# Start-up overlapped with the first counting half, and the gathered bags served two features late instead of one

A Trainium2 kernel in raw Bass, reviewed for correctness before it was run.

## The reference

~~~python
import numpy as np
import jax
import jax.numpy as jnp
def _softmax(x, axis=-1):
    return jax.nn.softmax(x, axis=axis)
def _gelu(x):
    return jax.nn.gelu(x, approximate=True)
def _silu(x):
    return jax.nn.silu(x)
def _sigmoid(x):
    return jax.nn.sigmoid(x)
def _layernorm(x, axis=-1, eps=1e-05):
    m = jnp.mean(x, axis=axis, keepdims=True)
    v = jnp.var(x, axis=axis, keepdims=True)
    return (x - m) / jnp.sqrt(v + eps)
def _scatter_add(tgt, idx, src, axis=0):
    return tgt.at[idx].add(src)
def _segment_sum(src, seg, n):
    return jax.ops.segment_sum(src, seg, n)
kernel_name = 'mk_rec_standalone_d1_rec_r8_12985b'
def setup_inputs(seed: int=0):
    np.random.seed(seed)
    _w = jnp.asarray
    def _rec_inputs():
        import jax
        import jax.numpy as jnp
        _rk = jax.random.key(seed)
        r_ids = jax.random.randint(jax.random.fold_in(_rk, 1), (512, 32, 20), 0, 12500, jnp.int32)
        r_lengths = jax.random.randint(jax.random.fold_in(_rk, 2), (512, 32), 0, 21, jnp.int32)
        return (r_ids, r_lengths)
    r_ids, r_lengths = _rec_inputs()
    def _L0_rec_setup():
        import jax, jax.numpy as jnp
        import numpy as np
        B, F, V, L, E = (512, 32, 12500, 20, 64)
        key = jax.random.key(seed)
        k1, k2, k3 = jax.random.split(key, 3)
        ids = jax.random.randint(k1, (B, F, L), 0, V, dtype=jnp.int64)
        lengths = jax.random.randint(k2, (B, F), 0, L + 1, dtype=jnp.int64)
        tables = jax.random.normal(k3, (F, V, E), dtype=jnp.float32) * 0.02
        return {'ids': ids, 'lengths': lengths, 'tables': tables}
    _L0_rec_all = _L0_rec_setup()
    _L0_rec_in = {k: v for k, v in _L0_rec_all.items() if k in ('tables',)}
    del _L0_rec_all
    return {'r_ids': r_ids, 'r_lengths': r_lengths, 'L0_rec_tables': _L0_rec_in['tables']}
def reference(r_ids, r_lengths, L0_rec_tables):
    import jax
    import jax.numpy as jnp
    def _L0_rec_ref(ids, lengths, tables):
        import jax, jax.numpy as jnp
        import numpy as np
        B, F, V, L, E = (512, 32, 12500, 20, 64)
        F_, V_, E_ = tables.shape
        Bq, _, L_ = ids.shape
        flat = tables.reshape(F_ * V_, E_)
        offs = jnp.arange(F_, dtype=ids.dtype)[None, :, None] * V_
        emb = flat[ids + offs]
        mask = (jnp.arange(L_) < lengths[..., None]).astype(emb.dtype)
        pooled = jnp.einsum('bfle,bfl->bfe', emb, mask)
        out = pooled.reshape(Bq, F_ * E_)
        return jnp.nan_to_num(out)
    y = _L0_rec_ref(r_ids, r_lengths, L0_rec_tables)
    return y
_drawn_inputs = setup_inputs
def setup_inputs(seed=0):
    import zlib
    import numpy as np
    out = dict(_drawn_inputs(seed))
    spreads = {}
    factors = {}
    for name, (base, spread) in spreads.items():
        noise = np.random.default_rng([zlib.crc32(name.encode()), seed]).standard_normal(out[name].shape)
        drawn = base * np.exp(spread * noise) if base else spread * noise
        out[name] = jnp.asarray(drawn.astype(out[name].dtype))
    for name, factor in factors.items():
        out[name] = (out[name] * factor).astype(out[name].dtype)
    return out
~~~

## The kernel before

This version passed the check below.

~~~python
from contextlib import ExitStack
import concourse.bass as bass
from concourse import mybir
P = 128
M = 15
TRIO = 3
GROUP = 2 * TRIO
SETS = 3
PARTS = 3
CHUNKS = 7
PER_CHUNK = 6
LAG = 3
SLOW = 2
BUFFERS = 4
FIFTH = (0, 2, 1, 3, 4)
UP = (True, True, False, False, True)
BUFFER = (0, 1, 0, 2, 3)
SLOTS = len(BUFFER)
NEXT = ((2, 0), (1, 1), (0, 1), (3, 1), (4, 1))
SKIP = 1 << 22
DMA_SCRATCH = 15 * 1024
FMAX = 3.4028234663852886e38
MAGIC = 12582912.0
ALU = mybir.AluOpType
ACT = mybir.ActivationFunctionType
F32 = mybir.dt.float32
F16 = mybir.dt.float16
BF16 = mybir.dt.bfloat16
I32 = mybir.dt.int32
U8 = mybir.dt.uint8
AX_X = mybir.AxisListType.X
def geometry(B, V):
    J = -(-V // P)
    HALF = B // 2
    return J, HALF, 1 + CHUNKS * PER_CHUNK
def build_embedding_bag(nc, ids, lengths, tables, lookup_ids, lookup_lengths, lookup_place, ramps, triangle,
                        out_counted, out_gathered):
    B, F, L = ids.shape
    _, V, E = tables.shape
    J, HALF, GROUPS = geometry(B, V)
    G = F - M
    BLOCKS = B // P
    TILES = BLOCKS * G
    RANKS = TILES * P
    RECORD = L + 1
    WIDE = J * TRIO
    JC = J // CHUNKS
    CE = JC * E
    PADDED = GROUPS * GROUP
    N = M * 2 * GROUPS
    FULL, EXTRA = TILES // SLOTS, TILES % SLOTS
    TAKES = [FULL + (1 if k < EXTRA else 0) for k in range(SLOTS)]
    by_fifth = sorted(range(SLOTS), key=lambda k: FIFTH[k])
    FIRST = [sum(TAKES[m] for m in by_fifth[:FIFTH[k]]) for k in range(SLOTS)]
    COLUMN = [sum(TAKES[:k]) for k in range(SLOTS)]
    assert 0 < EXTRA and M - 2 <= FULL <= M and J % CHUNKS == 0 and PADDED >= HALF
    assert TRIO * L <= 64 and WIDE <= 512 and HALF == 2 * P and 2 * PARTS * E <= 512
    assert (M - 1) * V + J * P <= F * V and F * V + SKIP < 1 << 24
    table_rows = tables.rearrange("f v e -> (f v) e")
    sorted_records = nc.dram_tensor("sorted_records", (RANKS, RECORD), I32, kind="Internal").ap()
    counted_rows = out_counted.rearrange("(m p) n -> p m n", p=P)
    with ExitStack() as ctx:
        def sb(name, shape, dt):
            return ctx.enter_context(nc.sbuf_tensor(name, shape, dt))
        def psum(name, shape, dt):
            return ctx.enter_context(nc.psum_tensor(name, shape, dt))
        def sem(name):
            return ctx.enter_context(nc.semaphore(name))
        counts = [sb(f"counts{h}", [P, J, PADDED], BF16) for h in range(2)]
        table = sb("table", [P, PARTS, J * E], F32)
        onehot_p = sb("onehot_p", [P, PER_CHUNK // 2 + 1, P, 2], BF16)
        onehot_j = sb("onehot_j", [P, PER_CHUNK + 1, WIDE], BF16)
        ramp = sb("ramp", [P, 2 * P + WIDE], F16)
        place = sb("place", [P, 2], F32)
        p_of = sb("p_of", [P, N], U8)
        p_now = sb("p_now", [P, 2, GROUPS], F16)
        j_of = sb("j_of", [P, N], F16)
        pooled = sb("pooled", [P, BLOCKS * E], F32)
        row_now = sb("row_now", [P, BUFFERS, RECORD], I32)
        rows = sb("rows", [P, BUFFERS, L * E], F32)
        summed = sb("summed", [P, SLOTS * E], F32)
        place_summed = sb("place_summed", [P, SLOTS], I32)
        gathered = sb("gathered", [P, SLOTS * E], F32)
        place_now = sb("place_now", [P, SLOTS], I32)
        depth = sb("depth", [P, TILES], I32)
        arrival = sb("arrival", [P, TILES], I32)
        zero = sb("zero", [P, 1], F32)
        is_nan = sb("is_nan", [P, max(BLOCKS, SLOTS) * E], U8)
        rank = summed[:].bitcast(I32)[:, 0:TILES]
        scratch = counts[1][:].rearrange("p a b -> p (a b)").bitcast(I32)
        at = [0]
        def piece(n, dt=I32):
            at[0] += n
            v = scratch[:, at[0] - n:at[0]]
            return v if dt == I32 else v.bitcast(dt)
        look_id, look_len = piece(N), piece(N)
        work_a, work_b = piece(N, F32), piece(N, F32)
        id_tile = piece(TILES * L).rearrange("p (k n) -> p k n", k=BLOCKS)
        len_tile = piece(TILES)
        first_row = piece(G * L).rearrange("p (f l) -> p f l", l=L)
        position = piece(G * L).rearrange("p (f l) -> p f l", l=L)
        masked = piece(G * L).rearrange("p (f l) -> p f l", l=L)
        value = piece(L + 1)
        last_rank = piece(TILES)
        length = piece(TILES, F32)
        has = piece((L + 1) * TILES, F32)
        until = piece((L + 1) * TILES, F32)
        before = piece(L + 1, F32)
        shift = piece(L + 1, F32)
        below = piece(L + 1, F32)
        rank_f, depth_f, arrival_f = piece(TILES, F32), piece(TILES, F32), piece(TILES, F32)
        halves = piece(P + L + 1).bitcast(F16)
        tri, has_sum, before_h = halves[:, 0:2 * P], halves[:, 2 * P:2 * P + L + 1], halves[:, 2 * P + L + 1:2 * (P + L + 1)]
        record_words = rows[:].rearrange("p s n -> p (s n)").bitcast(I32)[:, (BUFFERS * L * E - TILES * RECORD):]
        records = record_words.rearrange("p (t w) -> p t w", w=RECORD)
        pairs = [psum(f"pairs{s}", [P, 2, 512], F32) for s in range(SETS)]
        sums = [psum(f"sums{h}", [P, 512], F32) for h in range(2)]
        ramps_in = sem("ramps_in")
        lookups_in = sem("lookups_in")
        gather_ids_in = sem("gather_ids_in")
        iotas_done = sem("iotas_done")
        prepared = sem("prepared")
        table_in = [sem(f"table_in{c}") for c in range(CHUNKS)]
        table_landed = sem("table_landed")
        rest_done = sem("rest_done")
        parts_ready = sem("parts_ready")
        table_used = sem("table_used")
        onehots_ready = sem("onehots_ready")
        counted = sem("counted")
        counts_saved = sem("counts_saved")
        sums_done = sem("sums_done")
        sums_read = sem("sums_read")
        p_now_ready = sem("p_now_ready")
        clean_step = sem("clean_step")
        waited = sem("waited")
        pooled_ready = sem("pooled_ready")
        pooled_stored = sem("pooled_stored")
        pooled_free = sem("pooled_free")
        lengths_in = sem("lengths_in")
        length_counts = sem("length_counts")
        ranked = sem("ranked")
        records_ready = sem("records_ready")
        records_out = sem("records_out")
        records_gone = sem("records_gone")
        first_rows_in = sem("first_rows_in")
        depths_ready = sem("depths_ready")
        buffer_zeroed = [sem(f"buffer_zeroed{s}") for s in range(SLOTS)]
        row_now_in = [sem(f"row_now_in{s}") for s in range(SLOTS)]
        gathered_free = sem("gathered_free")
        fill_begun = sem("fill_begun")
        rows_in = [sem(f"rows_in{s}") for s in range(SLOTS)]
        added = sem("added")
        gathered_ready = sem("gathered_ready")
        gathered_stored = sem("gathered_stored")
        def group(f, h, c, i):
            return f * (2 * GROUPS) + c * PER_CHUNK + (h * GROUPS + i + 1)
        def buffer_p(i):
            return (0, 0) if i < 0 else (1 + i // 2, i % 2)
        def pair(h, i):
            return pairs[(h + i + 1) % SETS]
        def tile(b, k):
            return FIRST[k] + b if UP[k] else FIRST[k] + TAKES[k] - 1 - b
        def first_in_buffer(k):
            return BUFFER.index(BUFFER[k]) == k
        def known(n, below):
            return isinstance(n, int) and n < below
        block = ctx.enter_context(nc.Block())
        @block.sync
        def _(sp):
            sp.dma_start(look_id, lookup_ids).then_inc(lookups_in, 16)
            sp.dma_start(look_len, lookup_lengths).then_inc(lookups_in, 16)
            sp.dma_start(ramp[:], ramps).then_inc(ramps_in, 16)
            sp.dma_start(place[:], lookup_place).then_inc(ramps_in, 16)
            sp.sem_inc(pooled_free, 1)
            def load(f, c):
                src = table_rows[bass.ds(f * V, J * P), :].rearrange("(p j) e -> p (j e)", j=J)
                sp.dma_start(table[:, 0, c * CE:(c + 1) * CE], src[:, c * CE:(c + 1) * CE]).then_inc(table_in[c], 16)
            def report(f, c):
                sp.wait_ge(table_in[c], f * 16 + 16)
                sp.sem_inc(table_landed, 1)
            def store(f):
                sp.wait_ge(pooled_ready, f + 1)
                sp.dma_start(counted_rows[:, :, bass.ds(f * E, E)],
                             pooled[:].rearrange("p (m e) -> p m e", e=E)).then_inc(pooled_stored, 16)
                sp.wait_ge(pooled_stored, f * 16 + 16)
                sp.sem_inc(pooled_free, 1)
            for c in range(CHUNKS):
                load(0, c)
            for c in range(CHUNKS):
                report(0, c)
            with sp.Fori(1, M) as f:
                for c in range(CHUNKS):
                    if c < CHUNKS - 1:
                        sp.wait_ge(table_used, (f - 1) * (CHUNKS - 1) + (c + 1))
                    else:
                        sp.wait_ge(sums_done, 2 * f)
                    load(f, c)
                    if c:
                        report(f, c - 1)
                report(f, CHUNKS - 1)
                store(f - 1)
            store(M - 1)
        @block.gpsimd
        def _(pool):
            for out, pattern, base, by in (
                (value, [[1, L + 1]], 0, 0),
                (first_row, [[V, G], [0, L]], M * V, 0),
                (position, [[0, G], [1, L]], 0, 0),
                (records[:, :, L], [[P, TILES]], 0, 1),
            ) + tuple(
                (last_rank[:, COLUMN[k]:COLUMN[k] + TAKES[k]], [[P if UP[k] else -P, TAKES[k]]], tile(0, k) * P + P - 1, 0)
                for k in range(SLOTS)
            ):
                nc.gpsimd.iota(out, pattern=pattern, base=base, channel_multiplier=by).then_inc(iotas_done, 1)
            last_row = pool.to_reg(F * V - 1)
            pool.sem_inc(gathered_free, 1)
            pool.wait_ge(records_ready, 1)
            for t in range(TILES):
                nc.gpsimd.indirect_dma_start(
                    out=sorted_records, out_offset=bass.IndirectOffsetOnAxis(ap=rank[:, t:t + 1], axis=0),
                    in_=records[:, t, :], in_offset=None).then_inc(records_out, 16)
            pool.wait_ge(records_out, 16 * TILES)
            for k in range(SLOTS):
                if first_in_buffer(k):
                    nc.gpsimd.dma_start(row_now[:, BUFFER[k], :],
                                        sorted_records[tile(0, k) * P:(tile(0, k) + 1) * P, :]).then_inc(first_rows_in, 16)
            nc.gpsimd.memset(record_words, 0).then_inc(records_gone, 1)
            pool.wait_ge(records_gone, 1)
            pool.wait_ge(depths_ready, 1)
            pool.wait_ge(first_rows_in, 16 * BUFFERS)
            def gather(b, k):
                pool.wait_ge(buffer_zeroed[k], b + 1)
                refills = b if first_in_buffer(k) else b + 1
                if not known(refills, 1):
                    pool.wait_ge(row_now_in[k], refills * 16)
                pool.sem_inc(fill_begun, 1)
                n = pool.value_load(depth[0:1, bass.ds(b + COLUMN[k], 1)], min_val=1, max_val=L)
                with ExitStack() as deeper:
                    for l in range(L):
                        if l:
                            deeper.enter_context(pool.If(n > l))
                        nc.gpsimd.indirect_dma_start(
                            out=rows[:, BUFFER[k], l * E:(l + 1) * E], out_offset=None, in_=table_rows,
                            in_offset=bass.IndirectOffsetOnAxis(ap=row_now[:, BUFFER[k], l:l + 1], axis=0),
                            bounds_check=last_row, oob_is_err=False).then_inc(rows_in[k], 16)
            def put(b, slots):
                pool.wait_ge(gathered_ready, b + 1)
                pool.sem_inc(fill_begun, 1)
                for k in range(slots):
                    nc.gpsimd.indirect_dma_start(
                        out=out_gathered, out_offset=bass.IndirectOffsetOnAxis(ap=place_now[:, k:k + 1], axis=0),
                        in_=gathered[:, k * E:(k + 1) * E], in_offset=None).then_inc(gathered_stored, 16)
            def free_gathered(b):
                pool.wait_ge(gathered_stored, (b + 1) * (16 * SLOTS))
                pool.sem_inc(gathered_free, 1)
            def batch(b, slots, first=False):
                for k in range(slots):
                    if k == 2 and not first:
                        put(b - 1, SLOTS)
                    if k == 4 and not first:
                        free_gathered(b - 1)
                    gather(b, k)
                if not first and slots < 3:
                    put(b - 1, SLOTS)
                if not first and slots < SLOTS:
                    free_gathered(b - 1)
            batch(0, SLOTS, first=True)
            with pool.Fori(1, FULL) as b:
                batch(b, SLOTS)
            batch(FULL, EXTRA)
            put(FULL, EXTRA)
            pool.wait_ge(gathered_stored, 16 * TILES)
        @block.scalar
        def _(act):
            act.dma_start(len_tile.rearrange("p (k f) -> p k f", k=BLOCKS),
                          lengths[:, M:F].rearrange("(k p) f -> p k f", p=P)).then_inc(lengths_in, 16)
            act.dma_start(tri, triangle).then_inc(lengths_in, 16)
            act.dma_start(id_tile, ids[:, M:F, :].rearrange("(k p) f l -> p k (f l)", p=P)).then_inc(gather_ids_in, 16)
            def save_counts(f, h, c, i):
                g = PER_CHUNK * c + (i + 1)
                act.wait_ge(counted, group(f, h, c, i) + 1)
                dst = counts[h][:, :, bass.ds(g * GROUP, GROUP)].rearrange("p j (t b) -> p t j b", t=2)
                src = pair(h, i)[:, :, 0:WIDE].rearrange("p t (j b) -> p t j b", b=TRIO)
                nc.scalar.activation(dst, src, ACT.Copy).then_inc(counts_saved, 1)
            def refill(b, k):
                act.wait_ge(added, b * SLOTS + (k + 1))
                n, later = NEXT[k]
                act.dma_start(row_now[:, BUFFER[k], :],
                              sorted_records[bass.ds(tile(b + later, n) * P, P), :]).then_inc(row_now_in[n], 16)
                nc.scalar.activation(rows[:, BUFFER[k], :], zero[:].to_broadcast([P, L * E]),
                                     ACT.Copy).then_inc(buffer_zeroed[n], 1)
            def feature(f, served):
                for h in range(2):
                    save_counts(f, h, 0, -1)
                    turns = {0: ((0, 2), (2, CHUNKS)), 1: ((0, 1), (1, CHUNKS - SLOW + 1), (CHUNKS - SLOW + 1, CHUNKS))}[h]
                    slots = {0: ((0,), ()), 1: ((1,), (2,), (3, 4))}[h]
                    for (lo, hi), ks in zip(turns, slots):
                        with act.Fori(lo, hi) as c:
                            for i in range(PER_CHUNK):
                                save_counts(f, h, c, i)
                        for k in ks:
                            if served and (not isinstance(f, int) or refilled(f - 1, k)):
                                refill(f - 1, k)
            def refilled(b, k):
                n, later = NEXT[k]
                return b < TAKES[k] and b + later < TAKES[n]
            feature(0, False)
            with act.Fori(1, min(M, FULL)) as f:
                feature(f, True)
            for f in range(min(M, FULL), M):
                feature(f, True)
            for b in range(M - 1, FULL + 1):
                for k in range(SLOTS):
                    if refilled(b, k):
                        refill(b, k)
        @block.tensor
        def _(pe):
            def count(f, h, c, i):
                n = group(f, h, c, i)
                pe.wait_ge(onehots_ready, n + 1)
                free = n - (SETS - 2 if h == 0 and c == 0 and i < 1 else SETS - 1)
                if not known(free, 1):
                    pe.wait_ge(counts_saved, free)
                k, x = buffer_p(i)
                for t in range(2):
                    last = nc.tensor.matmul(pair(h, i)[:, t, 0:WIDE], onehot_p[64 * t:64 * t + 64, k, :, x],
                                            onehot_j[64 * t:64 * t + 64, i + 1, :], start=True, stop=True)
                last.then_inc(counted, 1)
            parts = table[:].bitcast(BF16).rearrange("p t (j e x) -> p t j e x", e=E, x=2)
            def multiply(h, j0, j1):
                for j in range(j0, j1):
                    for k in range(HALF // P):
                        last = nc.tensor.matmul(sums[h][:, k * PARTS * E:(k + 1) * PARTS * E],
                                                counts[h][:, j, k * P:(k + 1) * P], parts[:, :, j, :, 1],
                                                start=(j == 0 and k == 0), stop=(j == J - 1), skip_group_check=True)
                if j1 == J:
                    last.then_inc(sums_done, 1)
                elif h == 1 and j1 % JC == 0:
                    last.then_inc(table_used, 1)
            def phase(f, h, with_counts=True, with_products=True):
                if with_counts:
                    count(f, h, 0, -1)
                if with_products:
                    pe.wait_ge(counts_saved, group(f, h, 0, -1))
                    free = 2 * f + (h - 1)
                    if not known(free, 1):
                        pe.wait_ge(sums_read, free)
                for c in range(CHUNKS):
                    for i in range(PER_CHUNK):
                        if with_counts:
                            count(f, h, c, i)
                        if with_products:
                            if h == 1 and i == 0:
                                pe.wait_ge(parts_ready, f * CHUNKS + (c + 1))
                            multiply(1 - h, c * JC + i * JC // PER_CHUNK, c * JC + (i + 1) * JC // PER_CHUNK)
            pe.wait_ge(length_counts, 1)
            at_rank = pairs[0][:, 0, 0:L + 1]
            nc.tensor.matmul(at_rank, tri[:, 0:P], has_sum, start=True, stop=False)
            nc.tensor.matmul(at_rank, tri[:, P:2 * P], before_h, start=False, stop=True)
            nc.tensor.matmul(pairs[0][:, 1, 0:L + 1], tri[:, P:2 * P], before_h, start=True, stop=True).then_inc(ranked, 1)
            phase(0, 0, with_products=False)
            phase(0, 1)
            with pe.Fori(1, M) as f:
                for h in range(2):
                    phase(f, h)
            phase(M, 0, with_counts=False)
        @block.vector
        def _(dve):
            done = [0]
            def step(ins):
                done[0] += 1
                ins.then_inc(prepared, 1)
                dve.wait_ge(prepared, done[0])
            def rows_of_block(k):
                idx = records[:, k * G:(k + 1) * G, 0:L]
                lens = len_tile[:, k * G:(k + 1) * G].unsqueeze(2).to_broadcast([P, G, L])
                nc.vector.tensor_tensor(masked, position, lens, ALU.is_ge)
                step(nc.vector.tensor_tensor(idx, id_tile[:, k, :].rearrange("p (f l) -> p f l", l=L), first_row, ALU.add))
                step(nc.vector.scalar_tensor_tensor(out=idx, in0=masked, scalar=float(SKIP), in1=idx,
                                                    op0=ALU.mult, op1=ALU.add))
            def by_value(x):
                return x.rearrange("p (v t) -> p v t", t=TILES)
            def over_tiles(x):
                return x.unsqueeze(2).to_broadcast([P, L + 1, TILES])
            def count_lengths():
                step(nc.vector.tensor_scalar(length, len_tile, 0.0, float(L), ALU.max, ALU.min))
                step(nc.vector.tensor_tensor(by_value(has), length.unsqueeze(1).to_broadcast([P, L + 1, TILES]),
                                             over_tiles(value), ALU.is_equal))
                step(nc.vector.tensor_tensor_scan(until, has, has, 0.0, ALU.add, ALU.max))
                ends = by_value(until)[:, :, TILES - 1]
                nc.vector.memset(before[:, 0:1], 0.0)
                step(nc.vector.tensor_copy(before[:, 1:L + 1], ends[:, 0:L]))
                nc.vector.tensor_copy(before_h, before)
                nc.vector.tensor_tensor(has_sum, ends, before, ALU.subtract).then_inc(length_counts, 1)
            def rank_bags():
                dve.wait_ge(ranked, 1)
                step(nc.vector.scalar_tensor_tensor(out=shift, in0=pairs[0][:, 0, 0:L + 1], scalar=-1.0, in1=before,
                                                    op0=ALU.add, op1=ALU.subtract))
                nc.vector.tensor_copy(below, pairs[0][:, 1, 0:L + 1])
                step(nc.vector.tensor_tensor(by_value(until), by_value(until), over_tiles(shift), ALU.add))
                step(nc.vector.tensor_tensor(until, until, has, ALU.mult))
                step(nc.vector.tensor_reduce(out=rank_f, in_=until.rearrange("p (v t) -> p t v", t=TILES),
                                             axis=AX_X, op=ALU.add))
                nc.vector.tensor_copy(rank, rank_f).then_inc(records_ready, 1)
            def find_depths():
                fits = has[:, 0:TILES * L].rearrange("p (t l) -> p t l", l=L)
                step(nc.vector.tensor_tensor(fits, below[:, 1:L + 1].unsqueeze(1).to_broadcast([P, TILES, L]),
                                             last_rank.unsqueeze(2).to_broadcast([P, TILES, L]), ALU.is_le))
                step(nc.vector.tensor_reduce(out=depth_f, in_=fits, axis=AX_X, op=ALU.add))
                step(nc.vector.tensor_scalar(depth_f, depth_f, 1.0, None, ALU.max))
                for k in range(SLOTS):
                    mine = slice(COLUMN[k], COLUMN[k] + TAKES[k])
                    nc.vector.tensor_tensor_scan(arrival_f[:, mine], depth_f[:, mine], depth_f[:, mine], 0.0, ALU.add, ALU.max)
                step(nc.vector.tensor_copy(depth[:], depth_f))
                step(nc.vector.tensor_scalar(arrival[:], arrival_f, 16.0, None, ALU.mult))
                dve.sem_inc(depths_ready, 1)
            def columns_of_lookups():
                step(nc.vector.tensor_scalar(work_a, look_id, 1.0 / J, 0.5 / J - 0.5, ALU.mult, ALU.add))
                step(nc.vector.tensor_scalar(work_b, work_a, MAGIC, MAGIC, ALU.add, ALU.subtract))
                nc.vector.tensor_copy(p_of[:], work_b)
                step(nc.vector.scalar_tensor_tensor(out=work_a, in0=work_b, scalar=-float(J), in1=look_id,
                                                    op0=ALU.mult, op1=ALU.add))
                step(nc.vector.tensor_scalar(work_b, work_a, float(TRIO), place[:, 1:2], ALU.mult, ALU.add))
                step(nc.vector.scalar_tensor_tensor(out=j_of[:], in0=look_len, scalar=place[:, 0:1], in1=work_b,
                                                    op0=ALU.is_gt, op1=ALU.mult))
            ramp_twice = ramp[:, 0:2 * P].rearrange("p (n x) -> p n x", x=2)
            def onehots(f, h, c, i):
                n = group(f, h, c, i)
                free = n - (PER_CHUNK - 2) if i % 2 == 0 else n - (PER_CHUNK - 1)
                if not known(free, 1):
                    dve.wait_ge(counted, free)
                k, x = buffer_p(i)
                if i < 0:
                    nc.vector.tensor_scalar(onehot_p[:, k, :, x], ramp_twice[:, :, 0], p_of[:, bass.ds(n, 1)], None,
                                            ALU.is_equal)
                elif x == 0:
                    mine = p_now[:, h, bass.ds(c * PER_CHUNK + (i + 1), 2)]
                    nc.vector.tensor_tensor(onehot_p[:, k, :, :], ramp_twice,
                                            mine.unsqueeze(1).to_broadcast([P, P, 2]), ALU.is_equal)
                nc.vector.tensor_scalar(onehot_j[:, i + 1, :], ramp[:, 2 * P:], j_of[:, bass.ds(n, 1)], None,
                                        ALU.is_equal).then_inc(onehots_ready, 1)
            def start_half(f, h):
                nc.vector.tensor_copy(p_now[:, h, :], p_of[:, bass.ds(group(f, h, 0, -1), GROUPS)]).then_inc(p_now_ready, 1)
                onehots(f, h, 0, -1)
                dve.wait_ge(p_now_ready, 2 * f + (h + 1))
                dve.sem_inc(waited, 1)
            def upper_halves(t):
                return table[:, t, :].bitcast(BF16).rearrange("p (n x) -> p n x", x=2)[:, :, 1]
            def cut_rest(f, c, part, parts, k):
                sl = bass.ds(c * CE + part * CE // parts, CE // parts)
                if part == 0:
                    dve.wait_ge(table_landed, f * CHUNKS + c + 1)
                nc.vector.tensor_tensor(table[:, 1, sl], table[:, 0, sl], upper_halves(0)[:, sl],
                                        ALU.subtract).then_inc(rest_done, 1)
            def cut_low(f, c, part, parts, k):
                sl = bass.ds(c * CE + part * CE // parts, CE // parts)
                dve.wait_ge(rest_done, f * (CHUNKS + SLOW) + k + 1)
                cut = nc.vector.tensor_tensor(table[:, 2, sl], table[:, 1, sl], upper_halves(1)[:, sl], ALU.subtract)
                if part == parts - 1:
                    cut.then_inc(parts_ready, 1)
            def nan_to_num(y, x, k):
                w = x.shape[1]
                nc.vector.tensor_tensor(is_nan[:, 0:w], x, x, ALU.not_equal).then_inc(clean_step, 1)
                nc.vector.tensor_scalar(y, x, FMAX, -FMAX, ALU.min, ALU.max).then_inc(clean_step, 1)
                dve.wait_ge(clean_step, k * 2 + 2)
                dve.sem_inc(waited, 1)
                return nc.vector.copy_predicated(y, is_nan[:, 0:w], zero[:].to_broadcast([P, w]))
            def read_sums(f, h):
                dve.wait_ge(sums_done, 2 * f + (h + 1))
                if h == 0:
                    dve.wait_ge(pooled_free, f + 1)
                nc.vector.tensor_reduce(
                    out=pooled[:, 2 * h * E:2 * (h + 1) * E].rearrange("p (k e) -> p k e", e=E),
                    in_=sums[h][:, 0:2 * PARTS * E].rearrange("p (k t e) -> p k e t", t=PARTS, e=E),
                    axis=AX_X, op=ALU.add).then_inc(sums_read, 1)
            def clean_pooled(f, uses):
                dve.wait_ge(sums_read, 2 * f + 3)
                nan_to_num(pooled[:], pooled[:], uses).then_inc(pooled_ready, 1)
            def add_rows(b, k):
                rows_then = dve.value_load(arrival[0:1, bass.ds(b + COLUMN[k], 1)], min_val=16, max_val=16 * L * (FULL + 1))
                dve.wait_ge(rows_in[k], rows_then)
                nc.vector.tensor_reduce(out=summed[:, k * E:(k + 1) * E],
                                        in_=rows[:, BUFFER[k], :].rearrange("p (l e) -> p e l", e=E),
                                        axis=AX_X, op=ALU.add)
                nc.vector.tensor_copy(place_summed[:, k:k + 1], row_now[:, BUFFER[k], L:L + 1]).then_inc(added, 1)
            def clean_gathered(b, slots, uses):
                dve.wait_ge(added, b * SLOTS + slots)
                dve.wait_ge(gathered_free, b + 1)
                nc.vector.tensor_copy(place_now[:, 0:slots], place_summed[:, 0:slots])
                nan_to_num(gathered[:, 0:slots * E], summed[:, 0:slots * E], uses).then_inc(gathered_ready, 1)
            def chunk(f, h, c, *cut):
                for i in range(PER_CHUNK):
                    onehots(f, h, c, i)
                    if cut and i == 1:
                        cut_rest(f, *cut)
                    if cut and i == 4:
                        cut_low(f, *cut)
            def feature(f, slots):
                first = isinstance(f, int) and f == 0
                start_half(f, 0)
                if first:
                    for c in range(LAG):
                        chunk(f, 0, c)
                else:
                    chunk(f, 0, 0)
                    if slots > 0:
                        add_rows(f - 1, 0)
                    with dve.Fori(1, LAG) as c:
                        chunk(f, 0, c)
                    read_sums(f - 1, 0)
                with dve.Fori(0, SLOW) as c:
                    chunk(f, 0, c * 2 + LAG, c, 0, 2, c * 2)
                    chunk(f, 0, c * 2 + (LAG + 1), c, 1, 2, c * 2 + 1)
                if first:
                    find_depths()
                elif slots > 1:
                    add_rows(f - 1, 1)
                start_half(f, 1)
                with dve.Fori(0, CHUNKS - SLOW) as c:
                    chunk(f, 1, c, c + SLOW, 0, 1, c + 2 * SLOW)
                if not first:
                    if slots > 2:
                        add_rows(f - 1, 2)
                    read_sums(f - 1, 1)
                with dve.Fori(CHUNKS - SLOW, CHUNKS) as c:
                    chunk(f, 1, c)
                if not first:
                    clean_pooled(f - 1, f * 2 - 2)
                    for k in range(3, slots):
                        add_rows(f - 1, k)
                    dve.wait_ge(pooled_ready, f)
                    clean_gathered(f - 1, slots, f * 2 - 1)
            nc.vector.memset(zero[:], 0.0)
            for s in range(BUFFERS):
                n = min(L * E, BUFFERS * L * E - TILES * RECORD - s * L * E)
                if n > 0:
                    nc.vector.memset(rows[:, s, 0:n], 0.0)
            dve.wait_ge(iotas_done, 4 + SLOTS)
            dve.wait_ge(lengths_in, 32)
            count_lengths()
            dve.wait_ge(gather_ids_in, 16)
            for k in range(BLOCKS):
                rows_of_block(k)
            rank_bags()
            for k in range(SLOTS):
                if first_in_buffer(k):
                    dve.sem_inc(buffer_zeroed[k], 1)
            dve.sem_inc(sums_read, 1)
            dve.wait_ge(ramps_in, 32)
            dve.wait_ge(lookups_in, 32)
            columns_of_lookups()
            feature(0, 0)
            with dve.Fori(1, min(M, FULL + 1)) as f:
                feature(f, SLOTS)
            for f in range(FULL + 1, M):
                feature(f, EXTRA)
            uses = 2 * M - 2
            for b in range(M - 1, FULL + 1):
                slots = SLOTS if b < FULL else EXTRA
                for k in range(slots):
                    add_rows(b, k)
                clean_gathered(b, slots, uses)
                uses += 1
            for h in range(2):
                read_sums(M - 1, h)
            clean_pooled(M - 1, uses)
def kernel(r_ids, r_lengths, L0_rec_tables):
    import numpy as np
    import concourse.bacc as bacc
    from concourse.bass_utils import run_bass_kernel_spmd
    ids, lengths, tables = (np.ascontiguousarray(a) for a in (r_ids, r_lengths, L0_rec_tables))
    B, F, L = ids.shape
    _, V, E = tables.shape
    J, HALF, GROUPS = geometry(B, V)
    TILES = B // P * (F - M)
    def by_group(a):
        padded = np.zeros((2, GROUPS * GROUP, M, L), a.dtype)
        padded[:, :HALF] = a.reshape(2, HALF, M, L)
        there = np.zeros((2, 64, M, 2, GROUPS), a.dtype)
        there[:, :TRIO * L] = padded.reshape(2, GROUPS, 2, TRIO, M, L).transpose(2, 3, 5, 4, 0, 1).reshape(
            2, TRIO * L, M, 2, GROUPS)
        return there.reshape(P, M * 2 * GROUPS)
    place = np.zeros((2, 64, 2), np.float32)
    place[:, :, 0] = 1 << 20
    place[:, :TRIO * L, 0] = np.arange(TRIO * L) % L
    place[:, :TRIO * L, 1] = 1 + np.arange(TRIO * L) // L
    ramps = np.concatenate([np.arange(2 * P) // 2, 1 + np.arange(J * TRIO)]).astype(np.float16)
    arrays = {
        "ids": ids,
        "lengths": lengths,
        "tables": tables,
        "lookup_ids": by_group(ids[:, :M]),
        "lookup_lengths": by_group(np.broadcast_to(lengths[:, :M, None], (B, M, L))),
        "lookup_place": place.reshape(P, 2),
        "ramps": np.tile(ramps, (P, 1)),
        "triangle": np.concatenate([np.triu(np.ones((P, P)), 1), np.ones((P, P))], axis=1).astype(np.float16),
    }
    nc = bacc.Bacc("TRN2", target_bir_lowering=False, num_devices=1, dynamic_dma_scratch_size=DMA_SCRATCH)
    args = [nc.dram_tensor(n, a.shape, mybir.dt.from_np(a.dtype), kind="ExternalInput").ap()
            for n, a in arrays.items()]
    args.append(nc.dram_tensor("out_counted", (B, M * E), F32, kind="ExternalOutput").ap())
    args.append(nc.dram_tensor("out_gathered", (TILES * P, E), F32, kind="ExternalOutput").ap())
    build_embedding_bag(nc, *args)
    got = run_bass_kernel_spmd(nc, [arrays], core_ids=[0]).results[0]
    tiles = got["out_gathered"].reshape(B // P, F - M, P, E).transpose(0, 2, 1, 3).reshape(B, (F - M) * E)
    return np.concatenate([got["out_counted"], tiles], axis=1)
~~~

## The change

The change hides the setup of the gather path behind useful work. Only the lookup columns of the first feature are prepared before counting starts. The length counting, record building, ranking, remaining columns and depth search are slotted between chunks of the first half, and the ranking matmuls move to the still idle `sums` banks. The zeroing of `rows` moves from the Vector engine to GpSimd. Because gathered rows now arrive later, each batch is added `DELAY = 2` features after its index, with a tail for the last batch.

~~~diff
--- before.py
+++ after.py
@@ -15,8 +15,9 @@
 FIFTH = (0, 2, 1, 3, 4)
 UP = (True, True, False, False, True)
 BUFFER = (0, 1, 0, 2, 3)
 SLOTS = len(BUFFER)
+DELAY = 2
 NEXT = ((2, 0), (1, 1), (0, 1), (3, 1), (4, 1))
 SKIP = 1 << 22
 DMA_SCRATCH = 15 * 1024
 FMAX = 3.4028234663852886e38
@@ -52,9 +53,9 @@
     TAKES = [FULL + (1 if k < EXTRA else 0) for k in range(SLOTS)]
     by_fifth = sorted(range(SLOTS), key=lambda k: FIFTH[k])
     FIRST = [sum(TAKES[m] for m in by_fifth[:FIFTH[k]]) for k in range(SLOTS)]
     COLUMN = [sum(TAKES[:k]) for k in range(SLOTS)]
-    assert 0 < EXTRA and M - 2 <= FULL <= M and J % CHUNKS == 0 and PADDED >= HALF
+    assert 0 < EXTRA and M - DELAY <= FULL <= M and J % CHUNKS == 0 and PADDED >= HALF
     assert TRIO * L <= 64 and WIDE <= 512 and HALF == 2 * P and 2 * PARTS * E <= 512
     assert (M - 1) * V + J * P <= F * V and F * V + SKIP < 1 << 24
     table_rows = tables.rearrange("f v e -> (f v) e")
     sorted_records = nc.dram_tensor("sorted_records", (RANKS, RECORD), I32, kind="Internal").ap()
@@ -86,8 +87,10 @@
         arrival = sb("arrival", [P, TILES], I32)
         zero = sb("zero", [P, 1], F32)
         is_nan = sb("is_nan", [P, max(BLOCKS, SLOTS) * E], U8)
         rank = summed[:].bitcast(I32)[:, 0:TILES]
+        FIRST_COLUMNS = slice(0, 2 * GROUPS)
+        OTHER_COLUMNS = slice(2 * GROUPS, N)
         scratch = counts[1][:].rearrange("p a b -> p (a b)").bitcast(I32)
         at = [0]
         def piece(n, dt=I32):
             at[0] += n
@@ -115,9 +118,10 @@
         records = record_words.rearrange("p (t w) -> p t w", w=RECORD)
         pairs = [psum(f"pairs{s}", [P, 2, 512], F32) for s in range(SETS)]
         sums = [psum(f"sums{h}", [P, 512], F32) for h in range(2)]
         ramps_in = sem("ramps_in")
-        lookups_in = sem("lookups_in")
+        first_lookups_in = sem("first_lookups_in")
+        other_lookups_in = sem("other_lookups_in")
         gather_ids_in = sem("gather_ids_in")
         iotas_done = sem("iotas_done")
         prepared = sem("prepared")
         table_in = [sem(f"table_in{c}") for c in range(CHUNKS)]
@@ -140,8 +144,9 @@
         length_counts = sem("length_counts")
         ranked = sem("ranked")
         records_ready = sem("records_ready")
         records_out = sem("records_out")
+        rows_zeroed = sem("rows_zeroed")
         records_gone = sem("records_gone")
         first_rows_in = sem("first_rows_in")
         depths_ready = sem("depths_ready")
         buffer_zeroed = [sem(f"buffer_zeroed{s}") for s in range(SLOTS)]
@@ -166,12 +171,14 @@
             return isinstance(n, int) and n < below
         block = ctx.enter_context(nc.Block())
         @block.sync
         def _(sp):
-            sp.dma_start(look_id, lookup_ids).then_inc(lookups_in, 16)
-            sp.dma_start(look_len, lookup_lengths).then_inc(lookups_in, 16)
+            sp.dma_start(look_id[:, FIRST_COLUMNS], lookup_ids[:, FIRST_COLUMNS]).then_inc(first_lookups_in, 16)
+            sp.dma_start(look_len[:, FIRST_COLUMNS], lookup_lengths[:, FIRST_COLUMNS]).then_inc(first_lookups_in, 16)
+            sp.dma_start(place[:], lookup_place).then_inc(ramps_in, 16)
             sp.dma_start(ramp[:], ramps).then_inc(ramps_in, 16)
-            sp.dma_start(place[:], lookup_place).then_inc(ramps_in, 16)
+            sp.dma_start(look_id[:, OTHER_COLUMNS], lookup_ids[:, OTHER_COLUMNS]).then_inc(other_lookups_in, 16)
+            sp.dma_start(look_len[:, OTHER_COLUMNS], lookup_lengths[:, OTHER_COLUMNS]).then_inc(other_lookups_in, 16)
             sp.sem_inc(pooled_free, 1)
             def load(f, c):
                 src = table_rows[bass.ds(f * V, J * P), :].rearrange("(p j) e -> p (j e)", j=J)
                 sp.dma_start(table[:, 0, c * CE:(c + 1) * CE], src[:, c * CE:(c + 1) * CE]).then_inc(table_in[c], 16)
@@ -213,8 +220,11 @@
             ):
                 nc.gpsimd.iota(out, pattern=pattern, base=base, channel_multiplier=by).then_inc(iotas_done, 1)
             last_row = pool.to_reg(F * V - 1)
             pool.sem_inc(gathered_free, 1)
+            room = BUFFERS * L * E - TILES * RECORD
+            all_rows = rows[:].rearrange("p s n -> p (s n)")
+            nc.gpsimd.memset(all_rows[:, 0:room], 0.0).then_inc(rows_zeroed, 1)
             pool.wait_ge(records_ready, 1)
             for t in range(TILES):
                 nc.gpsimd.indirect_dma_start(
                     out=sorted_records, out_offset=bass.IndirectOffsetOnAxis(ap=rank[:, t:t + 1], axis=0),
@@ -225,8 +235,12 @@
                     nc.gpsimd.dma_start(row_now[:, BUFFER[k], :],
                                         sorted_records[tile(0, k) * P:(tile(0, k) + 1) * P, :]).then_inc(first_rows_in, 16)
             nc.gpsimd.memset(record_words, 0).then_inc(records_gone, 1)
             pool.wait_ge(records_gone, 1)
+            pool.wait_ge(rows_zeroed, 1)
+            for k in range(SLOTS):
+                if first_in_buffer(k):
+                    pool.sem_inc(buffer_zeroed[k], 1)
             pool.wait_ge(depths_ready, 1)
             pool.wait_ge(first_rows_in, 16 * BUFFERS)
             def gather(b, k):
                 pool.wait_ge(buffer_zeroed[k], b + 1)
@@ -298,19 +312,20 @@
                         with act.Fori(lo, hi) as c:
                             for i in range(PER_CHUNK):
                                 save_counts(f, h, c, i)
                         for k in ks:
-                            if served and (not isinstance(f, int) or refilled(f - 1, k)):
-                                refill(f - 1, k)
+                            if served and (not isinstance(f, int) or refilled(f - DELAY, k)):
+                                refill(f - DELAY, k)
             def refilled(b, k):
                 n, later = NEXT[k]
                 return b < TAKES[k] and b + later < TAKES[n]
-            feature(0, False)
-            with act.Fori(1, min(M, FULL)) as f:
+            for f in range(DELAY):
+                feature(f, False)
+            with act.Fori(DELAY, min(M, FULL + DELAY - 1)) as f:
                 feature(f, True)
-            for f in range(min(M, FULL), M):
+            for f in range(min(M, FULL + DELAY - 1), M):
                 feature(f, True)
-            for b in range(M - 1, FULL + 1):
+            for b in range(M - DELAY, FULL + 1):
                 for k in range(SLOTS):
                     if refilled(b, k):
                         refill(b, k)
         @block.tensor
@@ -352,13 +367,15 @@
                         if with_products:
                             if h == 1 and i == 0:
                                 pe.wait_ge(parts_ready, f * CHUNKS + (c + 1))
                             multiply(1 - h, c * JC + i * JC // PER_CHUNK, c * JC + (i + 1) * JC // PER_CHUNK)
-            pe.wait_ge(length_counts, 1)
-            at_rank = pairs[0][:, 0, 0:L + 1]
-            nc.tensor.matmul(at_rank, tri[:, 0:P], has_sum, start=True, stop=False)
-            nc.tensor.matmul(at_rank, tri[:, P:2 * P], before_h, start=False, stop=True)
-            nc.tensor.matmul(pairs[0][:, 1, 0:L + 1], tri[:, P:2 * P], before_h, start=True, stop=True).then_inc(ranked, 1)
+                    if c == 0 and not with_products:
+                        rank_lengths()
+            def rank_lengths():
+                pe.wait_ge(length_counts, 1)
+                nc.tensor.matmul(sums[0][:, 0:L + 1], tri[:, 0:P], has_sum, start=True, stop=False)
+                nc.tensor.matmul(sums[0][:, 0:L + 1], tri[:, P:2 * P], before_h, start=False, stop=True)
+                nc.tensor.matmul(sums[1][:, 0:L + 1], tri[:, P:2 * P], before_h, start=True, stop=True).then_inc(ranked, 1)
             phase(0, 0, with_products=False)
             phase(0, 1)
             with pe.Fori(1, M) as f:
                 for h in range(2):
@@ -393,11 +410,11 @@
                 nc.vector.tensor_copy(before_h, before)
                 nc.vector.tensor_tensor(has_sum, ends, before, ALU.subtract).then_inc(length_counts, 1)
             def rank_bags():
                 dve.wait_ge(ranked, 1)
-                step(nc.vector.scalar_tensor_tensor(out=shift, in0=pairs[0][:, 0, 0:L + 1], scalar=-1.0, in1=before,
+                step(nc.vector.scalar_tensor_tensor(out=shift, in0=sums[0][:, 0:L + 1], scalar=-1.0, in1=before,
                                                     op0=ALU.add, op1=ALU.subtract))
-                nc.vector.tensor_copy(below, pairs[0][:, 1, 0:L + 1])
+                nc.vector.tensor_copy(below, sums[1][:, 0:L + 1])
                 step(nc.vector.tensor_tensor(by_value(until), by_value(until), over_tiles(shift), ALU.add))
                 step(nc.vector.tensor_tensor(until, until, has, ALU.mult))
                 step(nc.vector.tensor_reduce(out=rank_f, in_=until.rearrange("p (v t) -> p t v", t=TILES),
                                              axis=AX_X, op=ALU.add))
@@ -413,17 +430,35 @@
                     nc.vector.tensor_tensor_scan(arrival_f[:, mine], depth_f[:, mine], depth_f[:, mine], 0.0, ALU.add, ALU.max)
                 step(nc.vector.tensor_copy(depth[:], depth_f))
                 step(nc.vector.tensor_scalar(arrival[:], arrival_f, 16.0, None, ALU.mult))
                 dve.sem_inc(depths_ready, 1)
-            def columns_of_lookups():
-                step(nc.vector.tensor_scalar(work_a, look_id, 1.0 / J, 0.5 / J - 0.5, ALU.mult, ALU.add))
-                step(nc.vector.tensor_scalar(work_b, work_a, MAGIC, MAGIC, ALU.add, ALU.subtract))
-                nc.vector.tensor_copy(p_of[:], work_b)
-                step(nc.vector.scalar_tensor_tensor(out=work_a, in0=work_b, scalar=-float(J), in1=look_id,
+            def columns_of_lookups(part):
+                a, b = work_a[:, part], work_b[:, part]
+                step(nc.vector.tensor_scalar(a, look_id[:, part], 1.0 / J, 0.5 / J - 0.5, ALU.mult, ALU.add))
+                step(nc.vector.tensor_scalar(b, a, MAGIC, MAGIC, ALU.add, ALU.subtract))
+                nc.vector.tensor_copy(p_of[:, part], b)
+                step(nc.vector.scalar_tensor_tensor(out=a, in0=b, scalar=-float(J), in1=look_id[:, part],
                                                     op0=ALU.mult, op1=ALU.add))
-                step(nc.vector.tensor_scalar(work_b, work_a, float(TRIO), place[:, 1:2], ALU.mult, ALU.add))
-                step(nc.vector.scalar_tensor_tensor(out=j_of[:], in0=look_len, scalar=place[:, 0:1], in1=work_b,
+                step(nc.vector.tensor_scalar(b, a, float(TRIO), place[:, 1:2], ALU.mult, ALU.add))
+                step(nc.vector.scalar_tensor_tensor(out=j_of[:, part], in0=look_len[:, part], scalar=place[:, 0:1], in1=b,
                                                     op0=ALU.is_gt, op1=ALU.mult))
+            def between(c):
+                if c == 0:
+                    dve.wait_ge(iotas_done, 4 + SLOTS)
+                    dve.wait_ge(lengths_in, 32)
+                    count_lengths()
+                elif c <= 2:
+                    if c == 1:
+                        dve.wait_ge(gather_ids_in, 16)
+                    for k in range((c - 1) * BLOCKS // 2, c * BLOCKS // 2):
+                        rows_of_block(k)
+                elif c == 3:
+                    rank_bags()
+                elif c == 5:
+                    dve.wait_ge(other_lookups_in, 32)
+                    columns_of_lookups(OTHER_COLUMNS)
+                elif c == 6:
+                    find_depths()
             ramp_twice = ramp[:, 0:2 * P].rearrange("p (n x) -> p n x", x=2)
             def onehots(f, h, c, i):
                 n = group(f, h, c, i)
                 free = n - (PER_CHUNK - 2) if i % 2 == 0 else n - (PER_CHUNK - 1)
@@ -495,68 +530,65 @@
                         cut_rest(f, *cut)
                     if cut and i == 4:
                         cut_low(f, *cut)
             def feature(f, slots):
-                first = isinstance(f, int) and f == 0
                 start_half(f, 0)
-                if first:
-                    for c in range(LAG):
-                        chunk(f, 0, c)
-                else:
-                    chunk(f, 0, 0)
-                    if slots > 0:
-                        add_rows(f - 1, 0)
-                    with dve.Fori(1, LAG) as c:
-                        chunk(f, 0, c)
-                    read_sums(f - 1, 0)
+                chunk(f, 0, 0)
+                if slots > 0:
+                    add_rows(f - DELAY, 0)
+                with dve.Fori(1, LAG) as c:
+                    chunk(f, 0, c)
+                read_sums(f - 1, 0)
                 with dve.Fori(0, SLOW) as c:
                     chunk(f, 0, c * 2 + LAG, c, 0, 2, c * 2)
                     chunk(f, 0, c * 2 + (LAG + 1), c, 1, 2, c * 2 + 1)
-                if first:
-                    find_depths()
-                elif slots > 1:
-                    add_rows(f - 1, 1)
+                if slots > 1:
+                    add_rows(f - DELAY, 1)
+                second_half(f, slots)
+            def second_half(f, slots):
+                first = isinstance(f, int) and f == 0
                 start_half(f, 1)
                 with dve.Fori(0, CHUNKS - SLOW) as c:
                     chunk(f, 1, c, c + SLOW, 0, 1, c + 2 * SLOW)
+                if slots > 2:
+                    add_rows(f - DELAY, 2)
                 if not first:
-                    if slots > 2:
-                        add_rows(f - 1, 2)
                     read_sums(f - 1, 1)
                 with dve.Fori(CHUNKS - SLOW, CHUNKS) as c:
                     chunk(f, 1, c)
                 if not first:
-                    clean_pooled(f - 1, f * 2 - 2)
-                    for k in range(3, slots):
-                        add_rows(f - 1, k)
+                    clean_pooled(f - 1, uses_before(f))
+                for k in range(3, slots):
+                    add_rows(f - DELAY, k)
+                if slots:
                     dve.wait_ge(pooled_ready, f)
-                    clean_gathered(f - 1, slots, f * 2 - 1)
+                    clean_gathered(f - DELAY, slots, uses_before(f) + 1)
+            def uses_before(f):
+                return f - 1 if isinstance(f, int) and f <= DELAY else 2 * f - (DELAY + 1)
+            def first_half_of_all():
+                start_half(0, 0)
+                for c in range(CHUNKS):
+                    if c < LAG:
+                        chunk(0, 0, c)
+                    else:
+                        k = c - LAG
+                        chunk(0, 0, c, k // 2, k % 2, 2, k)
+                    between(c)
             nc.vector.memset(zero[:], 0.0)
-            for s in range(BUFFERS):
-                n = min(L * E, BUFFERS * L * E - TILES * RECORD - s * L * E)
-                if n > 0:
-                    nc.vector.memset(rows[:, s, 0:n], 0.0)
-            dve.wait_ge(iotas_done, 4 + SLOTS)
-            dve.wait_ge(lengths_in, 32)
-            count_lengths()
-            dve.wait_ge(gather_ids_in, 16)
-            for k in range(BLOCKS):
-                rows_of_block(k)
-            rank_bags()
-            for k in range(SLOTS):
-                if first_in_buffer(k):
-                    dve.sem_inc(buffer_zeroed[k], 1)
             dve.sem_inc(sums_read, 1)
             dve.wait_ge(ramps_in, 32)
-            dve.wait_ge(lookups_in, 32)
-            columns_of_lookups()
-            feature(0, 0)
-            with dve.Fori(1, min(M, FULL + 1)) as f:
+            dve.wait_ge(first_lookups_in, 32)
+            columns_of_lookups(FIRST_COLUMNS)
+            first_half_of_all()
+            second_half(0, 0)
+            for f in range(1, DELAY):
+                feature(f, 0)
+            with dve.Fori(DELAY, min(M, FULL + DELAY)) as f:
                 feature(f, SLOTS)
-            for f in range(FULL + 1, M):
+            for f in range(FULL + DELAY, M):
                 feature(f, EXTRA)
-            uses = 2 * M - 2
-            for b in range(M - 1, FULL + 1):
+            uses = uses_before(M)
+            for b in range(M - DELAY, FULL + 1):
                 slots = SLOTS if b < FULL else EXTRA
                 for k in range(slots):
                     add_rows(b, k)
                 clean_gathered(b, slots, uses)
~~~

## The check

The check is the build for the chip, then a run in the instruction-level simulator with its race detector on. The run must end, and the outputs must be finite and agree with the reference within bounds. The ways it can end:

A. it passes
B. a data race: two accesses to the same memory (SBUF, PSUM or DRAM) that nothing orders, a PSUM bank conflict among them
C. a semaphore race: a wait that different increments can meet, or an increment or clear that is not ordered with a wait and can change what the wait sees
D. deadlock or hang: instructions wait on each other for ever, whether the build finds the cycle, the simulator stops, or the run times out
E. NaN or inf turns up in an output or on the way
F. wrong values: finite, but they differ from the reference by more than the check allows
G. a read of memory that was never written or still holds another tile's data, or an access out of bounds
H. the build refuses the kernel: no space, an operand or instruction that the hardware rules do not allow, or a check of the builder such as low-precision accumulation
I. the chip stops the program with an error

## The review, before the run

Sizes: J=98, GROUPS=43, N=1290, TILES=68, FULL=13, EXTRA=3, TAKES=(14,14,14,13,13). The assert `M - DELAY <= FULL` holds as 13 <= 13.

**Scratch inside `counts[1]`.** This deserves the least trust, because counting now runs while scratch is live.
- The pieces use 11037 of 12642 words.
- The first half writes only `counts[0]`. The first write to `counts[1]` is `save_counts(0, 1, 0, -1)`, which waits for `counted` >= 44.
- That count needs `onehots_ready` >= 44, which Vector issues in `start_half(0, 1)`, after `between(6)`. Every scratch read is behind a `step` by then.
- PE's reads of `tri`, `has_sum` and `before_h` precede count 43 in PE order.
- The late lookup DMAs are waited for by `dve.wait_ge(other_lookups_in, 32)`.

**Ranking in `sums`.**
- `phase(0, 1)` does not wait on `sums_read`, since its `free` is 0. Its first product still follows `count(0, 1, 0, -1)`, hence `onehots_ready` >= 44, hence `rank_bags`.
- The early `sem_inc(sums_read, 1)` is harmless for `sums[1]`: `phase(1, 0)` first waits for `onehots_ready` >= 87.
- The first product's `start` clears the whole bank's written bits, so the 21 old columns do not leak in.
- No other engine touches those two banks meanwhile.

**Cycle at start.** PE stops in `rank_lengths` after count 6. Vector needs at most `counted` >= 1 to finish chunk 0 and reach `count_lengths`. `rank_bags` at c=3 then finds `ranked` coming. ACT and Pool supply their inputs without waiting on Vector.

**Columns.** `FIRST_COLUMNS` is 0:86, both halves of feature 0. The rest is ready at c=5, before feature 1 reads column 86.

**Cuts.** For chunks 3..6, k=0..3 gives (c, part) = (0,0), (0,1), (1,0), (1,1), as the old loop did. `rest_done` reaches 4, and the second half continues at k=4.

**Zeroing `rows`.** Pool clears words 0:3692 and, after `records_out`, words 3692:5120. It waits for both memsets before incrementing `buffer_zeroed` for slots 0, 1, 3 and 4. Slot 2 still gets its first increment from `refill(0, 0)`. ACT's later increments are chained through `rows_in` and `added`.

**Shifted batches.**
- Vector adds b=0..12 in features 2..14, then b=13 with three slots in the tail.
- ACT's loop runs f=2..13 (b=0..11), where all five refills are valid. f=14 filters b=12 to slots 0..2, and the tail does `refill(13, 0)`.
- Thus `buffer_zeroed` reaches 14 for slots 0, 1 and 2, and 13 for slots 3 and 4, exactly what Pool waits for.
- Each refill inside a feature still sits in ACT after a chunk that Vector emits no earlier than the matching add, except slots 3 and 4, which come after all saves of the feature. No cycle forms.
- In Pool's last batch, `put(12)` needs `gathered_ready` >= 13 from feature 14. `gather(13, 2)` needs tail `add_rows(13, 0)`. `free_gathered(12)` gives `gathered_free` 14, which `clean_gathered(13)` waits for.

**`clean_step`.** Earlier uses at feature f are f-1 pooled plus f-2 gathered, so 2f-3; f=1 gives 0. `uses_before(15)` is 27, and the tail uses 27 and then 28.

**`is_nan` reuse.** The `pooled_ready` wait remains wherever a gathered clean follows in a feature. Feature 1 has none, and its next use comes after the `p_now_ready` waits. In the tail, the `added` >= 68 wait comes first, then `sums_read` >= 31.

**`summed` as `rank`.** The first write in feature 2 follows `rows_in`, and so follows Pool's `records_out` wait.

**Shapes and build.** There are no new SBUF tensors and only two more semaphores. Static slices through `bass.ds` were already in use. `f - 2` stays non-negative in loops starting at 2. The arithmetic is unchanged, so the numerics do not move.

Remaining doubt is a detector objection to an ordering held only through a chain of engines.

A 0.86, B 0.04, C 0.02, D 0.03, E 0.01, F 0.01, G 0.01, H 0.02, I 0.00

Forecast: A

## The result

The version passed the check.

## Which parts matter

Each of these was run through the same check:

- the change without its part at lines 302 to 360 (from `if served and (not isinstance(f, int) or refilled(f - 1, k)):`) of the kernel before: deadlocked ("DeadlockException: Deadlock detected! / simulate(): machine quiescent with 27 timeline(s) still parked — deadlock: /   core 0 I-1916: parked on SemWait { wait: SyncWait { sync_type: semaphore, id: 118, ant_name: Some("counted"), wait_mode: sem_ge_imm, wait_value: Some(1), wait_reg: None }, receive_overhead_ns: 8 }")

## Why

**Start of the counting half.** This place is decided by a run. The new Vector order emits onehots before it counts lengths: `first_half_of_all` runs `start_half(0, 0)`, then `chunk(0, 0, 0)`, then `between(0)`, which calls `count_lengths()`. In that chunk, i=4 has n=5 and `free = n - (PER_CHUNK - 2)` = 1, so Vector waits for `counted` >= 1 before it can raise `length_counts`.

PE must therefore finish group 0 before it waits for `length_counts`. The new `rank_lengths()` is called only after chunk 0 of `phase(0, 0, with_products=False)`, when PE has issued groups 0 to 6.

With the part at lines 302 to 360 left out, `pe.wait_ge(length_counts, 1)` stands ahead of every `count`. PE waits for Vector, Vector waits at `dve.wait_ge(counted, free)` for PE, and ACT's first `save_counts` waits on the same value. The run stopped on `counted` with wait value 1, which fits. Both Vector and ACT wait on that value, so the message does not say which one is I-1916.

Placing the ranking too late would also close a cycle. After the whole of `phase(0, 0)`, PE would need 43 onehots, while Vector stops at `dve.wait_ge(ranked, 1)` in `between(3)` with 25 emitted (not run).

**PSUM for the ranking.** `pair(h, i)` rotates all three `pairs`, and by group 6 ACT is reading them. Ranking moved to `sums[0]` and `sums[1]`, which no product has used yet. The first product follows `count(0, 1, 0, -1)`, which needs `onehots_ready` >= 44; Vector gives that after `rank_bags`. The `start` of the first product into each of the two banks then discards the ranking values there. Keeping `pairs[0]` at the new position could have overlapped ACT's reads (not run).

**Scratch inside `counts[1]`.** The first half writes `counts[0]` only. The first write to `counts[1]` needs `counted` >= 44, so it follows `find_depths()` and the second `columns_of_lookups`. Moving either past `start_half(0, 1)` would let ACT overwrite live scratch (not run).

**Zeroed rows.** Pool clears `all_rows[:, 0:room]` (3692 words) early and `record_words` after `records_out`. It waits for `records_gone` and `rows_zeroed` before it raises `buffer_zeroed`. Without the two waits, a gather would rest on Pool order alone (not run).

**Two features of delay.** Vector adds batches 0 to 12 in features 2 to 14 and batch 13 in the tail. ACT uses the same `f - DELAY`. With `f - 1` kept in ACT, it would wait inside a feature for an add that Vector makes one feature later, while PE needs ACT's saves (not run alone). `uses_before(15)` = 27 equals the 14 pooled and 13 gathered cleans already made.

**What is not settled.** The left-out part held both the ACT delay and the PE ranking. It stopped before any group was counted, so it says nothing of the ACT half, and no run isolates the banks, the scratch, the zeroing or the `clean_step` numbers. For those, the pass and the code are the evidence.

## On a chip

The pass shows nothing of the time won. The SBUF page of the Trainium skill says that VectorE and GpSimd share a port pair as an exclusive lock, so the memset moved to GpSimd may block, or be blocked by, Vector instructions in a 2-port perf mode. No chip run or timing is shown.

## The review in hindsight

The forecast of A was right. The deciding step was "Cycle at start", which set PE's stop "after count 6" against Vector's need for "at most `counted` >= 1 to finish chunk 0". The leave-out fits that step: with the `length_counts` wait ahead of all counts, the run parks on `counted` >= 1, a value on which both Vector and ACT wait.

The counts for the shifted batches, `buffer_zeroed` and `clean_step` come out the same when worked again, and the scratch size of 11037 words out of 12642 is right.

The review named the scratch in `counts[1]` as the place deserving the least trust. It closed it with the `counted` >= 44 wait, but no run tests that place alone. No real flaw was found.

## What to carry to other kernels

When setup on one engine is moved in between pieces of a steady pipeline, check where the matching wait stands on every other engine, and count how many pieces each can issue before its next wait. Here the PE wait for `length_counts` had to stand after at least the first group, because Vector needs that group counted before it reaches the setup. Leaving the PE wait where it was, in a part that also held the ACT delay, deadlocked before any group was counted.
